# A change to a kernel

A Trainium2 kernel in raw Bass. Each change is traced through the code before it is run; then its result is given, and at the end why.

## The inputs

From the reference program:

~~~python
kernel_name = 'mk_gps_d1_gnn_r32_e59c22'
~~~

The reference program's inputs, by name, type and shape:

~~~text
x: float32 [50000, 256]
src: int32 [50000]
dst: int32 [50000]
edge_attr_64: float32 [50000, 64]
L0_gnn_W_edge: float32 [64, 64]
L0_gnn_W_n2m: float32 [128, 256]
L0_gnn_Wq: float32 [128, 128]
L0_gnn_bq: float32 [128]
L0_gnn_Wk: float32 [128, 128]
L0_gnn_bk: float32 [128]
L0_gnn_Wv: float32 [128, 128]
L0_gnn_bv: float32 [128]
L0_gnn_We: float32 [128, 64]
L0_gnn_Wskip: float32 [128, 128]
L0_gnn_bskip: float32 [128]
L0_gnn_Wbeta: float32 [1, 384]
L0_gnn_W_m2n: float32 [256, 128]
L0_mix_wq: float32 [256, 256]
L0_mix_bq: float32 [256]
L0_mix_wk: float32 [256, 256]
L0_mix_bk: float32 [256]
L0_mix_wv: float32 [256, 256]
L0_mix_bv: float32 [256]
L0_mix_wo: float32 [256, 256]
L0_mix_bo: float32 [256]
L0_ffn_weight: float32 [256, 256]
L0_ffn_bias: float32 [256]
~~~

## The kernel

This version passes the check below. Parts that the changes do not touch are left out, as marked.

~~~python
from contextlib import ExitStack
import concourse.bass as bass
from concourse import mybir
F32 = mybir.dt.float32
F32R = mybir.dt.float32r
BF16 = mybir.dt.bfloat16
I32 = mybir.dt.int32
ALU = mybir.AluOpType
ACT = mybir.ActivationFunctionType
AX_X = mybir.AxisListType.X
P = 128
N, D = 50000, 256
E, R = 50000, 64
C, H = 128, 4
# ... lines 15 to 18 left out
T = 4
U = T * P
NU = -(-N // U)
LAST = N - U
DUP = (NU - 1) * U - LAST
EPS = 1e-5
BIG = 1e30
# ... lines 26 to 31 stand in the diff
class Step:
    def __init__(self, i, k, total, cycle=2, apart=None):
        self.i, self.k, self.total, self.cycle, self.apart = i, k, total, cycle, apart
        self.j = cycle * i + k
        self.s = k % 2
        self.static = isinstance(i, int)
    def slot(self, n):
        return self.k % n
    def back(self, n):
        k = (self.k - n) % self.cycle
        return Step(self.i + (self.k - n - k) // self.cycle, k, self.total, self.cycle, self.apart)
    def ahead(self, n):
        return self.back(-n)
    def wait_count(self, eng, semaphore, value):
        wait = eng.wait_ge(semaphore, value)
        if self.apart is not None:
            wait.then_inc(self.apart, 1)
    def valid(self):
        return not self.static or 0 <= self.j < self.total
    def last(self):
        return self.static and self.j == self.total - 1
    def wait(self, eng, semaphore, per_step=1):
        self.wait_count(eng, semaphore, (self.j + 1) * per_step)
    def wait_free(self, eng, semaphore, per_step=1, slots=2):
        if not self.static or self.j >= slots:
            self.wait_count(eng, semaphore, (self.j - slots + 1) * per_step)
    def wait_dma(self, eng, slot_semaphores, dmas=1):
        n = len(slot_semaphores)
        uses = self.i * (self.cycle // n) + self.k // n + 1
        self.wait_count(eng, slot_semaphores[self.slot(n)], uses * (16 * dmas))
    def wait_dma_free(self, eng, slot_semaphores, dmas=1):
        n = len(slot_semaphores)
        if not self.static or self.j >= n:
            uses = self.i * (self.cycle // n) + self.k // n
            self.wait_count(eng, slot_semaphores[self.slot(n)], uses * (16 * dmas))
def sweep(eng, total, lead, lag, body, cycle=2, apart=None, reach=1):
    head = -(-lead // cycle) * cycle
    end = (total - 1 - reach) // cycle * cycle
    for j in range(head):
        body(Step(j // cycle, j % cycle, total, cycle, apart))
    with eng.Fori(head // cycle, end // cycle) as i:
        for k in range(cycle):
            body(Step(i, k, total, cycle, apart))
    for j in range(end, total + lag):
        body(Step(j // cycle, j % cycle, total, cycle, apart))
# ... lines 77 to 89 left out
        first = LAST if u == NU - 1 else u * U
# ... lines 91 to 94 left out
class Split:
    def __init__(self, t, name, shape):
        self.high, self.low = t.sb(name + "_high", shape, F32R), t.sb(name + "_low", shape, F32R)
    def fill(self, nc, dve, frm, semaphore, done):
        nc.vector.tensor_copy(self.high[:], frm).then_inc(semaphore, 1)
        dve.wait_ge(semaphore, done + 1)
        nc.vector.tensor_tensor(self.low[:], frm, self.high[:], ALU.subtract).then_inc(semaphore, 1)
def split_matmul(nc, out, lhs, rhs, cols, row, start, stop):
    nc.tensor.matmul(out, lhs.low[cols], rhs.high[row], start=start, stop=False)
    nc.tensor.matmul(out, lhs.high[cols], rhs.low[row], start=False, stop=False)
    return nc.tensor.matmul(out, lhs.high[cols], rhs.high[row], start=False, stop=stop)
class Tools:
# ... lines 107 to 109 left out
    def sb(self, name, shape, dt=F32):
        return self.ctx.enter_context(self.nc.sbuf_tensor(name, shape, dt))
    def psum(self, name, shape, dt=F32):
        return self.ctx.enter_context(self.nc.psum_tensor(name, shape, dt))
    def sem(self, name):
        semaphore = self.ctx.enter_context(self.nc.semaphore(name))
# ... lines 116 to 126 left out
    def sems(self, *names):
        return [self.sem(n) for n in names]
    def slots(self, name, n=2):
        return [self.sem(f"{name}{s}") for s in range(n)]
def scatter_positions(nc, K, pos, tiles, semaphore):
    for n in tiles:
        nc.gpsimd.indirect_dma_start(
            out=K.pos_tab[:, :], out_offset=bass.IndirectOffsetOnAxis(ap=pos[:, n:n + 1], axis=0),
            in_=pos[:, T + n:T + n + 1], in_offset=None, bounds_check=N - 1, oob_is_err=False,
            ).then_inc(semaphore, 16)
def setup(nc, A, K):
    with ExitStack() as ctx:
# ... lines 139 to 166 left out
        psB = t.psum("setup_psB", [P, 512])
# ... lines 168 to 170 left out
        psF = t.psum("setup_psF", [P, 512])
        psG = t.psum("setup_psG", [P, 512])
        psH = t.psum("setup_psH", [P, 512])
        weights_in, index_in, edges_filled, const_set, const_done = t.sems(
            "weights_in", "index_in", "edges_filled", "const_set", "const_done")
# ... lines 176 to 183 stand in the diff
            (wedge_nat[:], A["L0_gnn_W_edge"]),
# ... lines 185 to 210 left out
        with nc.Block() as block:
# ... lines 212 to 267 left out
            def _(dve):
# ... lines 269 to 303 left out
                for r in range(1, 3):
                    to = b_sum[:, 1] if r == 1 else K.b_parts[:]
                    dve.wait_ge(parts, 6 + r)
                    nc.vector.scalar_tensor_tensor(out=to, in0=b_part[:, r], scalar=K.ident[0:3, r:r + 1],
                                                   in1=b_sum[:, r - 1], op0=ALU.mult, op1=ALU.add).then_inc(parts, 1)
                K.mixq.fill(nc, dve, mixq[:], split, 0)
                K.mixk.fill(nc, dve, mixk[:], split, 2)
# ... lines 311 to 316 stand in the diff
            def _(pe):
# ... lines 318 to 342 left out
            def _(act):
# ... lines 344 to 351 stand in the diff
def row_of(v):
    return v.rearrange("(a n) -> a n", a=1)
def project(nc, A, K):
    with ExitStack() as ctx:
        t = Tools(nc, ctx)
        xt = [t.sb(f"pj_x{s}", [P, T, D]) for s in range(4)]
        xn = [t.sb(f"pj_xn{s}", [P, T, D]) for s in range(2)]
        bn = [t.sb(f"pj_bn{s}", [P, T, 6]) for s in range(2)]
        mv = [t.sb(f"pj_mv{s}", [P, T, 2]) for s in range(2)]
        ve = [t.sb(f"pj_ve{s}", [P, T]) for s in range(2)]
        mr = [t.sb(f"pj_mr{s}", [P, T, 2]) for s in range(2)]
# ... lines 363 to 365 left out
        pos = [t.sb(f"pj_pos{s}", [P, 2 * T], I32) for s in range(4)]
        psT = [t.psum(f"pj_psT{c}", [P, U]) for c in range(DC)]
        psM = [t.psum(f"pj_psM{s}", [P, U]) for s in range(2)]
        psP = [t.psum(f"pj_psP{n}", [P, 4 * C]) for n in range(T)]
        x_in, tabs_out = t.slots("pj_x_in", 4), t.slots("pj_tabs_out")
        pos_out, pos_done = K.project_pos_out, t.sem("pj_pos_done")
# ... lines 372 to 377 left out
        with nc.Block() as block:
            @block.sync
            def _(sp):
# ... lines 381 to 383 left out
                def body(st):
                    if st.static and st.j == 0:
                        load(st)
                        load(st.ahead(1))
                    if st.ahead(2).valid():
                        load(st.ahead(2))
                    done = st.back(5)
                    if done.valid():
                        done.wait(sp, p_added, T)
                        if done.last():
                            done.back(1).wait_dma(sp, tabs_out, 3)
                        for tab, lo, hi in ((K.kv_tab, 0, 2 * C), (K.q_tab, 2 * C, 3 * C), (K.skip_tab, 3 * C, 4 * C)):
                            sp.dma_start(tiles(tab, done), pr[done.s][:, :, lo:hi]).then_inc(tabs_out[done.s], 16)
# ... lines 397 to 399 left out
            @block.vector
# ... lines 401 to 407 stand in the diff
                        for n in range(T):
                            nc.vector.bn_stats(bn[st.s][:, n, :], xt[st.slot(4)][:, n, :]).then_inc(bn_done, 1)
# ... lines 410 to 435 left out
            def _(pool):
                def body(st):
# ... lines 438 to 447 left out
                    if kept.valid():
                        kept.wait(pool, mr_done)
                        nc.gpsimd.tensor_copy(K.stat_at(kept.j), mr[kept.s][:].rearrange("p t a -> p (t a)")
                                              ).then_inc(stat_done, 1)
# ... lines 452 to 462 stand in the diff
                    if st.valid():
                        st.wait(pe, xn_done, T)
                        if not (st.static and st.j == 0):
# ... lines 466 to 524 left out
        xn = [t.sb(f"at_xn{s}", [P, T, D + 1]) for s in range(6)]
        mr = [t.sb(f"at_mr{s}", [P, T, 2]) for s in range(2)]
        xnT = [Split(t, f"at_xnT{s}", [P, DC, U]) for s in range(2)]
        z1 = [t.sb(f"at_z1{s}", [P, T, D]) for s in range(2)]
        ex = [t.sb(f"at_ex{s}", [P, T, D]) for s in range(2)]
        phi = [t.sb(f"at_phi{s}", [P, T, D]) for s in range(2)]
# ... lines 531 to 606 left out
                def body(st):
                    if st.valid():
                        gather(st)
# ... lines 610 to 892 left out
        psG = t.psum("ro_psG", [P, DC, D])
# ... lines 894 to 948 left out
def aggregate(nc, A, K):
    with ExitStack() as ctx:
        t = Tools(nc, ctx)
        vj = [t.sb(f"ag_vj{s}", [P, T, C]) for s in range(4)]
# ... lines 953 to 959 stand in the diff
        psW = [t.psum(f"ag_psW{s}", [P, U]) for s in range(2)]
        psG = [t.psum(f"ag_psG{s}", [P, U]) for s in range(2)]
        psR = [t.psum(f"ag_psR{s}", [P, T, C]) for s in range(2)]
        vj_in, wg_in, rows_out = t.slots("ag_vj_in", 4), t.slots("ag_wg_in", 4), t.slots("ag_rows_out", 4)
        v_turned, v_copied, w_spread, msg_done, run_done, run_turned, rows_done, pos_done = t.sems(
            "ag_v_turned", "ag_v_copied", "ag_w_spread", "ag_msg_done", "ag_run_done", "ag_run_turned",
            "ag_rows_done", "ag_pos_done")
        pos_out = K.aggregate_pos_out
        with nc.Block() as block:
            @block.sync
            def _(sp):
# ... lines 971 to 978 left out
                def body(st):
                    if st.static and st.j == 0:
                        load(st)
# ... lines 982 to 995 stand in the diff
            def _(pe):
                def body(st):
                    if st.valid():
                        st.wait_dma(pe, vj_in)
                        st.wait_free(pe, v_copied)
# ... lines 1001 to 1019 stand in the diff
                    if st.valid():
# ... lines 1021 to 1065 stand in the diff
    with ExitStack() as ctx:
        t = Tools(nc, ctx)
        def two(name, shape, dt=F32):
            return [t.sb(f"cb_{name}{s}", shape, dt) for s in range(2)]
        def two_split(name, shape):
            return [Split(t, f"cb_{name}{s}", shape) for s in range(2)]
        xt = [t.sb(f"cb_x{s}", [P, HT, D]) for s in range(8)]
        ax = [t.sb(f"cb_ax{s}", [P, HT, 2, C]) for s in range(8)]
        mr, xn = two("mr", [P, HT * 2]), two("xn", [P, HT, D])
        xnT, qnT, xmT = [two_split(n, [P, DC, HT * P]) for n in ("xnT", "qnT", "xmT")]
        qnF = two("qnF", [P, DC, HT * P])
# ... lines 1077 to 1085 stand in the diff
        psN = t.psum("cb_psN", [P, DC, HT * P])
        psO = t.psum("cb_psO", [P, HT * P])
        psF = t.psum("cb_psF", [P, HT, D])
        psM = t.psum("cb_psM", [P, DC, HT * P])
        psY = t.psum("cb_psY", [P, HT, D])
# ... lines 1091 to 1097 stand in the diff
            @block.sync
            def _(sp):
# ... lines 1100 to 1111 left out
                def body(st):
# ... lines 1113 to 1118 left out
                    if done.valid():
                        done.wait(sp, S["y"])
                        if done.static and half_unit(done) == NU - 1:
                            done.back(1).wait_dma(sp, y_out)
                            done.back(2).wait_dma(sp, y_out)
                        sp.dma_start(half_rows(K.out, done), y[done.s][:]).then_inc(y_out[done.s], 16)
                sweep(sp, 2 * NU, 16, 8, body, cycle=8, apart=K.sp_waits)
                for s in range(2):
# ... lines 1127 to 1135 stand in the diff
                        col = st.s * HT + n
                        nc.gpsimd.indirect_dma_start(
                            out=ax[st.slot(8)][:, n, 0, :], out_offset=None, in_=K.run_tab[:, :],
                            in_offset=bass.IndirectOffsetOnAxis(ap=last_edge[st.slot(8) // 2][:, col:col + 1], axis=0),
                            ).then_inc(agg_in[st.slot(8)], 16)
# ... lines 1141 to 1165 stand in the diff
                        dif_of.wait_dma(pool, agg_in, HT)
                        dif_of.wait_free(pool, S["o"])
# ... lines 1168 to 1180 stand in the diff
            @block.vector
# ... lines 1182 to 1202 stand in the diff
                        d.wait_free(dve, S["xm"], HT, slots=4)
                        nc.vector.tensor_tensor(x1[d.slot(4)][:], xt[d.slot(8)][:], psF[:], ALU.add).then_inc(S["x1"], 1)
                    if e.valid():
                        e.wait(dve, S["Y"])
# ... lines 1207 to 1217 left out
                    if d.valid():
                        d.wait(dve, S["x1"])
                        for n in range(HT):
                            nc.vector.bn_stats(bn[d.s][:, n, :], x1[d.slot(4)][:, n, :]).then_inc(S["bn"], 1)
                    if a.valid():
                        a.wait(dve, S["phi"])
                        nc.vector.tensor_tensor(pk[a.s][:], psQ[a.s][:], rowwise(K.ksum[:], [P, HT, D]), ALU.mult
# ... lines 1225 to 1258 stand in the diff
                        nc.vector.tensor_tensor(qn[a.s][:].rearrange("p t (h d) -> p t h d", h=MH),
                                                psQ[a.s][:].rearrange("p t (h d) -> p t h d", h=MH),
                                                rn[a.s][:].rearrange("p t (h a) -> p t h a", a=1)
                                                .to_broadcast([P, HT, MH, MC]), ALU.mult).then_inc(S["qn"], 1)
                sweep(dve, 2 * NU, 8, 8, body, cycle=8)
            @block.tensor
            def _(pe):
                def turn(ps, tile, st):
                    for c in range(DC):
                        for n in range(HT):
                            mm = nc.tensor.transpose(ps[:, c, n * P:(n + 1) * P], tile[:, n, c * P:(c + 1) * P],
                                                     K.ident[:])
                    return mm
                def bias(to, row):
                    nc.tensor.matmul(to, K.ones3[:], K.b_parts[:, row, :], start=True, stop=False)
                def not_first(st):
                    return not (st.static and st.j == 0)
                def body(st):
                    q, b, f, m, e = st.back(1), st.back(3), st.back(4), st.back(6), st.back(7)
                    if st.valid():
                        st.wait(pe, S["xn"], HT)
# ... lines 1280 to 1290 stand in the diff
                        for n in range(HT):
                            bias(psQ[q.s][:, n, :], 0)
                            for c in range(DC):
                                mm = split_matmul(nc, psQ[q.s][:, n, :], xnT[q.s], K.mixq,
# ... lines 1295 to 1300 stand in the diff
                            pe.wait_ge(S["Nh"], b.j)
# ... lines 1302 to 1314 stand in the diff
                            bias(psF[:, n, :], 1)
                            for c in range(DC):
# ... lines 1317 to 1324 stand in the diff
                        if not_first(e):
# ... lines 1326 to 1332 left out
                        mm.then_inc(S["Y"], 1)
                sweep(pe, 2 * NU, 8, 7, body, cycle=8)
# ... lines 1335 to 1340 stand in the diff
                    for n in range(HT):
                        nc.scalar.activation(xn[st.s][:, n, :], xt[st.slot(8)][:, n, :], ACT.Identity,
                                             scale=mr[st.s][:, 2 * n:2 * n + 1], bias=mr[st.s][:, 2 * n + 1:2 * n + 2]
                                             ).then_inc(S["xn"], 1)
                def body(st):
# ... lines 1346 to 1348 left out
                    if st.valid():
                        st.wait(act, S["T"])
# ... lines 1351 to 1361 stand in the diff
                        nc.scalar.activation(ex[a.s][:], psQ[a.s][:], ACT.Exp, bias=K.minus_one[:]).then_inc(S["ex"], 1)
# ... lines 1363 to 1368 stand in the diff
                        b.wait_free(act, S["Nl"])
# ... lines 1370 to 1376 stand in the diff
                        d.wait(act, S["rs"])
                        d.wait(act, S["sh"])
                        d.wait_free(act, S["M"])
                        for n in range(HT):
# ... lines 1381 to 1386 stand in the diff
        t = Tools(nc, ctx)
        self.out = out
        self.pool_waits, self.dve_waits, self.pe_waits, self.sp_waits = t.sems(
            "pool_waits", "dve_waits", "pe_waits", "sp_waits")
        self.project_pos_out, self.aggregate_pos_out = t.slots("pj_pos_out", 4), t.slots("ag_pos_out", 4)
        self.kv_in, self.qd_in, self.agg_in = t.slots("at_kv_in", 6), t.slots("at_qd_in", 6), t.slots("cb_agg_in", 8)
# ... lines 1393 to 1399 left out
        self.ident = t.sb("ident", [P, P])
# ... lines 1401 to 1411 left out
        self.b_parts = t.sb("b_parts", [3, 3, D], BF16)
# ... lines 1413 to 1419 stand in the diff
        self.src_cols, self.dst_cols = [t.sb(n, [P, NU, T], I32) for n in ("src_cols", "dst_cols")]
        self.pos_cols = t.sb("pos_cols", [P, NU, 2 * T], I32)
        self.same = t.sb("same", [NU, U + 1])
        self.pen = t.sb("pen", [NU, U + 1])
        self.stat = t.sb("stat", [P, NU, T * 2])
        self.M = t.sb("M", [P, DC, D + 1])
# ... lines 1426 to 1431 left out
    def stat_half(self, st):
        half = slice(st.s * T, (st.s + 1) * T)
        if st.static:
            return self.stat[:, half_unit(st), half]
        return self.stat[:, bass.ds(half_unit(st), 1), half].rearrange("p a b -> p (a b)")
    def cols_at(self, cols, j):
        if isinstance(j, int):
            return cols[:, j, :]
        return cols[:, bass.ds(j, 1), :].rearrange("p a b -> p (a b)")
# ... lines 1441 to 1443 left out
        K = Kept(nc, ctx, out)
# ... lines 1445 to 1461 left out
~~~

## The check

Each version is built for the chip and then run in the instruction-level simulator with its race detector on. The run must end, and the outputs must be finite and agree with the reference within bounds. A version can fail by a data race, a semaphore race, a deadlock, NaN or inf, wrong values, a read of memory that it has not written, or a refusal by the build. The simulator fills memory that was never written with NaN and refuses most reads of bytes that still belong to an earlier tile. The race detector takes semaphore waits and drains, with what follows from them, as order. Queue order serves between TensorE's matmuls and transposes, except in the row-tile case below; on another engine it does not order a compute instruction's write after an earlier compute instruction's read, whatever the distance. It also counts as data races, when nothing orders them, two engines on one PSUM bank and 32-partition quadrant, reads included; two matmuls from different row tiles of one tiling mode into one bank and quadrant; and two Pool instructions in which different Q7 cores both read or both write the same 16 partitions, the cores being counted from each operand's start partition. A wait on an engine's compute instruction covers its earlier compute instructions. Most reads of SBUF or PSUM bytes last written under another tensor's name are refused, padding included.

## Change 1, to the kernel above

~~~diff
--- before.py
+++ after.py
@@ -26,6 +26,7 @@
 SCALE = float(HC) ** -0.5
 WR = 3 * H + 1
 POS_ROWS = 125
+EARLY = 3
 NOWHERE = 1 << 20
 assert N % POS_ROWS == 0
 assert N == E and C == P and NU <= P and DUP % T == 0
@@ -176,8 +177,8 @@
         weights_turned, weT_ready, edgeT_ready, cols_turned, rows_turned = t.sems(
             "weights_turned", "weT_ready", "edgeT_ready", "cols_turned", "rows_turned")
         vec, dst_ready, rows_ready, parts = t.sems("setup_vec", "dst_ready", "rows_ready", "bias_parts")
-        sel_set, split, fills_set, edge_set, fills_out = t.sems(
-            "sel_set", "weights_split", "fills_set", "edge_set", "fills_out")
+        sel_set, split, fills_set, edge_set, fills_out, n2m_copied = t.sems(
+            "sel_set", "weights_split", "fills_set", "edge_set", "fills_out", "n2m_copied")
         loads = [
             (n2m_nat[:], A["L0_gnn_W_n2m"]),
             (we_nat[:], A["L0_gnn_We"]),
@@ -311,6 +312,8 @@
                 dve.wait_ge(weights_turned, 4)
                 K.kvqsT.fill(nc, dve, psA[:], split, 4)
                 K.ffnT.fill(nc, dve, psC[:].rearrange("p (c o) -> p c o", c=DC), split, 6)
+                dve.wait_ge(n2m_copied, 1)
+                K.m2nT.fill(nc, dve, psB[:, D:2 * D], split, 8)
                 nc.vector.tensor_tensor(K.gate_w[:, 0, :], wbeta[:, 0, :], wbeta[:, 2, :], ALU.add)
                 nc.vector.tensor_tensor(K.gate_w[:, 1, :], wbeta[:, 1, :], wbeta[:, 2, :], ALU.subtract)
             @block.tensor
@@ -344,8 +347,7 @@
                 act.wait_ge(weights_turned, 1)
                 nc.scalar.copy(weT[:], psD[0:R, 0:C]).then_inc(weT_ready, 1)
                 act.wait_ge(weights_turned, 4)
-                nc.scalar.copy(K.n2mT[:].rearrange("p c m -> p (c m)"), psB[:, 0:D])
-                nc.scalar.copy(K.m2nT[:], psB[:, D:2 * D])
+                nc.scalar.copy(K.n2mT[:].rearrange("p c m -> p (c m)"), psB[:, 0:D]).then_inc(n2m_copied, 1)
                 act.wait_ge(edgeT_ready, 1)
                 nc.scalar.copy(K.edgeT[:], psH[0:R, 0:C])
         t.clear()
@@ -401,7 +403,7 @@
             def _(dve):
                 def body(st):
                     if st.valid():
-                        st.wait_dma_free(dve, pos_out, T // 2)
+                        st.wait_dma_free(dve, pos_out, EARLY)
                         nc.vector.tensor_copy(pos[st.slot(4)][:], K.cols_at(K.pos_cols, st.j)).then_inc(pos_done, 1)
                         st.wait_dma(dve, x_in)
                         st.wait_free(dve, mv_done, T)
@@ -452,11 +454,11 @@
                     if st.valid():
                         st.wait(pool, pos_done)
                         if st.last():
-                            st.back(1).wait_dma(pool, pos_out, T // 2)
-                        scatter_positions(nc, K, pos[st.slot(4)], range(T // 2), pos_out[st.slot(4)])
+                            st.back(1).wait_dma(pool, pos_out, EARLY)
+                        scatter_positions(nc, K, pos[st.slot(4)], range(EARLY), pos_out[st.slot(4)])
                 sweep(pool, NU, 2, 1, body, cycle=4, apart=K.pool_waits)
                 for s in range(4):
-                    pool.wait_ge(pos_out[s], 16 * (T // 2) * len(range(s, NU, 4)))
+                    pool.wait_ge(pos_out[s], 16 * EARLY * len(range(s, NU, 4)))
             @block.tensor
             def _(pe):
                 def body(st):
@@ -953,7 +955,7 @@
         wg = [t.sb(f"ag_wg{s}", [WR, U], BF16) for s in range(4)]
         vT = [t.sb(f"ag_vT{s}", [P, U]) for s in range(2)]
         msg = [t.sb(f"ag_msg{s}", [P, U]) for s in range(2)]
-        run = [t.sb(f"ag_run{s}", [P, U]) for s in range(2)]
+        run = [t.sb(f"ag_run{s}", [P, U]) for s in range(4)]
         rows = [t.sb(f"ag_rows{s}", [P, T, C]) for s in range(4)]
         pos = [t.sb(f"ag_pos{s}", [P, 2 * T], I32) for s in range(4)]
         psV = [t.psum(f"ag_psV{s}", [P, U]) for s in range(2)]
@@ -982,14 +984,14 @@
                         load(st.ahead(1))
                     if st.ahead(2).valid():
                         load(st.ahead(2))
-                    done = st.back(3)
+                    done = st.back(4)
                     if done.valid():
                         done.wait(sp, rows_done)
                         if done.last():
                             done.back(1).wait_dma(sp, rows_out)
                         sp.dma_start(unit_rows(K.run_tab, done).rearrange("(t p) d -> p t d", p=P),
                                      rows[done.slot(4)][:]).then_inc(rows_out[done.slot(4)], 16)
-                sweep(sp, NU, 4, 3, body, cycle=4, reach=2)
+                sweep(sp, NU, 4, 4, body, cycle=4, reach=2)
                 for s in range(4):
                     sp.wait_ge(rows_out[s], 16 * len(range(s, NU, 4)))
             @block.tensor
@@ -1001,19 +1003,20 @@
                         for n in range(T):
                             mm = nc.tensor.transpose(psV[st.s][:, n * P:(n + 1) * P], vj[st.slot(4)][:, n, :], K.ident[:])
                         mm.then_inc(v_turned, 1)
+                    late = st.back(3)
+                    if late.valid():
+                        late.wait(pe, run_done)
+                        late.wait_free(pe, rows_done)
+                        for n in range(T):
+                            mm = nc.tensor.transpose(psR[late.s][:, n, :], run[late.slot(4)][:, n * P:(n + 1) * P], K.ident[:])
+                        mm.then_inc(run_turned, 1)
+                    if st.valid():
                         st.wait_dma(pe, wg_in)
                         st.wait_free(pe, run_done)
                         nc.tensor.matmul(psW[st.s][:], K.sel_w[:], wg[st.slot(4)][:], start=True, stop=True)
                         nc.tensor.matmul(psG[st.s][:], K.sel_m[:], wg[st.slot(4)][:], start=True, stop=True
                                          ).then_inc(w_spread, 1)
-                    late = st.back(2)
-                    if late.valid():
-                        late.wait(pe, run_done)
-                        late.wait_free(pe, rows_done)
-                        for n in range(T):
-                            mm = nc.tensor.transpose(psR[late.s][:, n, :], run[late.s][:, n * P:(n + 1) * P], K.ident[:])
-                        mm.then_inc(run_turned, 1)
-                sweep(pe, NU, 4, 2, body, cycle=4)
+                sweep(pe, NU, 4, 3, body, cycle=4)
             @block.scalar
             def _(act):
                 def body(st):
@@ -1021,45 +1024,51 @@
                         st.wait(act, v_turned)
                         st.wait_free(act, msg_done)
                         nc.scalar.copy(vT[st.s][:], psV[st.s][:]).then_inc(v_copied, 1)
-                    late = st.back(2)
+                    late = st.back(3)
                     if late.valid():
                         late.wait(act, run_turned)
                         late.wait_dma_free(act, rows_out)
                         nc.scalar.copy(rows[late.slot(4)][:], psR[late.s][:]).then_inc(rows_done, 1)
-                sweep(act, NU, 4, 2, body, cycle=4)
+                sweep(act, NU, 4, 3, body, cycle=4)
             @block.vector
             def _(dve):
-                def body(st):
-                    if st.valid():
-                        st.wait_dma_free(dve, pos_out, T // 2)
-                        nc.vector.tensor_copy(pos[st.slot(4)][:], K.cols_at(K.pos_cols, st.j)).then_inc(pos_done, 1)
-                        st.wait(dve, v_copied)
-                        st.wait(dve, w_spread)
-                        st.wait_free(dve, run_done)
-                        nc.vector.tensor_tensor(msg[st.s][:], vT[st.s][:], psW[st.s][:], ALU.mult).then_inc(msg_done, 1)
+                def position(st):
+                    st.wait_dma_free(dve, pos_out, T - EARLY)
+                    nc.vector.tensor_copy(pos[st.slot(4)][:], K.cols_at(K.pos_cols, st.j)).then_inc(pos_done, 1)
+                def body(st):
+                    if st.static and st.j == 0:
+                        position(st)
+                        position(st.ahead(1))
+                    if st.ahead(2).valid():
+                        position(st.ahead(2))
                     mid = st.back(1)
                     if mid.valid():
                         mid.wait(dve, msg_done)
-                        mid.wait_free(dve, run_turned)
+                        mid.wait_free(dve, run_turned, slots=4)
                         if mid.static and mid.j == 0:
                             first = 0.0
                         else:
                             dve.wait_ge(run_done, mid.j)
                             col = U - DUP if mid.last() else U
-                            first = run[1 - mid.s][:, col - 1:col]
-                        nc.vector.tensor_tensor_scan(run[mid.s][:], psG[mid.s][:], msg[mid.s][:], first,
+                            first = run[mid.back(1).slot(4)][:, col - 1:col]
+                        nc.vector.tensor_tensor_scan(run[mid.slot(4)][:], psG[mid.s][:], msg[mid.s][:], first,
                                                      ALU.mult, ALU.add).then_inc(run_done, 1)
+                    if st.valid():
+                        st.wait(dve, v_copied)
+                        st.wait(dve, w_spread)
+                        st.wait_free(dve, run_done)
+                        nc.vector.tensor_tensor(msg[st.s][:], vT[st.s][:], psW[st.s][:], ALU.mult).then_inc(msg_done, 1)
                 sweep(dve, NU, 4, 1, body, cycle=4)
             @block.gpsimd
             def _(pool):
                 def body(st):
                     st.wait(pool, pos_done)
                     if st.last():
-                        st.back(1).wait_dma(pool, pos_out, T // 2)
-                    scatter_positions(nc, K, pos[st.slot(4)], range(T // 2, T), pos_out[st.slot(4)])
+                        st.back(1).wait_dma(pool, pos_out, T - EARLY)
+                    scatter_positions(nc, K, pos[st.slot(4)], range(EARLY, T), pos_out[st.slot(4)])
                 sweep(pool, NU, 2, 0, body, cycle=4, apart=K.pool_waits)
                 for s in range(4):
-                    pool.wait_ge(pos_out[s], 16 * (T // 2) * len(range(s, NU, 4)))
+                    pool.wait_ge(pos_out[s], 16 * (T - EARLY) * len(range(s, NU, 4)))
         t.clear()
 def combine(nc, A, K):
     HT = 2
@@ -1077,9 +1086,11 @@
         ex, pk, qn = two("ex", [P, HT, D]), two("pk", [P, HT, D]), two("qn", [P, HT, D])
         nrm, rn = two("nrm", [P, HT, MH]), two("rn", [P, HT, MH])
         gp, gs, ge, beta = two("gp", [P, HT, 2 * C]), two("gs", [P, HT]), two("ge", [P, HT]), two("beta", [P, HT])
-        dif, o, oT = two("dif", [P, HT, C]), two("o", [P, HT, C]), two("oT", [P, HT * P])
+        dif, o = two("dif", [P, HT, C]), two("o", [P, HT, C])
+        oT, oF = two_split("oT", [P, HT * P]), two("oF", [P, HT * P])
         x1 = [t.sb(f"cb_x1{s}", [P, HT, D]) for s in range(4)]
         bn, mv, ve, sh = two("bn", [P, HT, 6]), two("mv", [P, HT, 2]), two("ve", [P, HT]), two("sh", [P, HT])
+        nm = two("nm", [P, HT])
         rs, xm, y = two("rs", [P, HT]), two("xm", [P, HT, D]), two("y", [P, HT, D])
         psT = t.psum("cb_psT", [P, DC, HT * P])
         psQ = [t.psum(f"cb_psQ{s}", [P, HT, D]) for s in range(2)]
@@ -1091,7 +1102,7 @@
         last_edge = [t.sb(f"cb_last_edge{s}", [P, T], I32) for s in range(4)]
         x_in, skip_in, agg_in = t.slots("cb_x_in", 8), t.slots("cb_skip_in", 8), K.agg_in
         edge_in, y_out = t.slots("cb_edge_in", 4), t.slots("cb_y_out")
-        names = ("mr xn T Th Tl q ex phi pk nrm nre rn qn N Nc Nh Nl gs ge gb beta dif db o O Oc F x1 bn mv ve rs sh "
+        names = ("mr xn T Th Tl q ex phi pk nrm nre rn qn N Nc Nh Nl gs ge gb beta dif db o O Oc Oh Ol F x1 bn mv ve nm rs sh "
                  "xm M Mh Ml Y y").split()
         S = {n: t.sem("cb_" + n) for n in names}
         with nc.Block() as block:
@@ -1127,9 +1138,6 @@
                     sp.wait_ge(y_out[s], 16 * NU)
             @block.gpsimd
             def _(pool):
-                def stat(st):
-                    st.wait_free(pool, S["xn"], HT)
-                    nc.gpsimd.tensor_copy(mr[st.s][:], K.stat_half(st)).then_inc(S["mr"], 1)
                 def gather(st):
                     unit_of(st).wait_dma(pool, edge_in)
                     for n in range(HT):
@@ -1141,25 +1149,29 @@
                 def body(st):
                     a, b, d = st.back(2), st.back(3), st.back(5)
                     if st.static and st.j == 0:
-                        stat(st)
                         gather(st)
                     if st.ahead(1).valid():
-                        stat(st.ahead(1))
                         st.ahead(1).wait_free(pool, S["gs"], HT, slots=8)
                         gather(st.ahead(1))
                     if d.valid():
                         d.wait(pool, S["mv"], HT)
                         nc.gpsimd.tensor_scalar(ve[d.s][:], mv[d.s][:, :, 1], EPS, None, ALU.add).then_inc(S["ve"], 1)
+                        nc.gpsimd.tensor_scalar(nm[d.s][:], mv[d.s][:, :, 0], -1.0, None, ALU.mult).then_inc(S["nm"], 1)
                         d.wait(pool, S["ve"])
                         d.wait_free(pool, S["xm"], HT)
-                        d.wait_free(pool, S["sh"])
                         nc.gpsimd.tensor_tensor(rs[d.s][:], ve[d.s][:], K.neg_half[:, 0:HT], ALU.pow
                                                 ).then_inc(S["rs"], 1)
+                        d.wait(pool, S["nm"])
+                        d.wait(pool, S["rs"])
+                        nc.gpsimd.tensor_tensor(sh[d.s][:], nm[d.s][:], rs[d.s][:], ALU.mult).then_inc(S["sh"], 1)
                     if b.valid():
                         b.wait(pool, S["Nh"])
                         b.wait_free(pool, S["F"])
                         nc.gpsimd.tensor_tensor(qnT[b.s].low[:], qnF[b.s][:], qnT[b.s].high[:], ALU.subtract
                                                 ).then_inc(S["Nl"], 1)
+                        b.wait(pool, S["Oh"])
+                        nc.gpsimd.tensor_tensor(oT[b.s].low[:], oF[b.s][:], oT[b.s].high[:], ALU.subtract
+                                                ).then_inc(S["Ol"], 1)
                     dif_of = st.back(1)
                     if dif_of.valid():
                         dif_of.wait_dma(pool, skip_in)
@@ -1168,13 +1180,8 @@
                         nc.gpsimd.tensor_tensor(dif[dif_of.s][:], ax[dif_of.slot(8)][:, :, 1, :],
                                                 ax[dif_of.slot(8)][:, :, 0, :], ALU.subtract).then_inc(S["dif"], 1)
                     if a.valid():
-                        a.wait(pool, S["beta"])
-                        a.wait(pool, S["dif"])
+                        a.wait(pool, S["db"], HT)
                         a.wait_free(pool, S["O"])
-                        nc.gpsimd.tensor_tensor(dif[a.s][:], dif[a.s][:],
-                                                beta[a.s][:].rearrange("p (t c) -> p t c", c=1)
-                                                .to_broadcast([P, HT, C]), ALU.mult).then_inc(S["db"], 1)
-                        a.wait(pool, S["db"])
                         nc.gpsimd.tensor_tensor(o[a.s][:], dif[a.s][:], ax[a.slot(8)][:, :, 0, :], ALU.add
                                                 ).then_inc(S["o"], 1)
                 sweep(pool, 2 * NU, 8, 5, body, cycle=8, apart=K.pool_waits)
@@ -1182,21 +1189,20 @@
             def _(dve):
                 def rowwise(tile, shape):
                     return tile.rearrange("p (a d) -> p a d", a=1).to_broadcast(shape)
-                def body(st):
-                    g = st.back(1)
+                def gate(st, n):
+                    if n == 0:
+                        st.wait_dma(dve, skip_in)
+                        st.wait_dma(dve, agg_in, HT)
+                        st.wait_free(dve, S["ge"])
+                    nc.vector.tensor_tensor_reduce(
+                        out=gp[st.s][:, n, :], in0=ax[st.slot(8)][:, n, :, :].rearrange("p a c -> p (a c)"),
+                        in1=K.gate_w[:].rearrange("p a c -> p (a c)"), scale=1.0, scalar=0.0,
+                        op0=ALU.mult, op1=ALU.add, accum_out=gs[st.s][:, n:n + 1]).then_inc(S["gs"], 1)
+                def body(st):
                     a = st.back(2)
                     d = st.back(5)
                     m = st.back(6)
                     e = st.back(8)
-                    if g.valid():
-                        g.wait_dma(dve, skip_in)
-                        g.wait_dma(dve, agg_in, HT)
-                        g.wait_free(dve, S["ge"])
-                        for n in range(HT):
-                            nc.vector.tensor_tensor_reduce(
-                                out=gp[g.s][:, n, :], in0=ax[g.slot(8)][:, n, :, :].rearrange("p a c -> p (a c)"),
-                                in1=K.gate_w[:].rearrange("p a c -> p (a c)"), scale=1.0, scalar=0.0,
-                                op0=ALU.mult, op1=ALU.add, accum_out=gs[g.s][:, n:n + 1]).then_inc(S["gs"], 1)
                     if d.valid():
                         d.wait(dve, S["F"])
                         d.wait_free(dve, S["y"], slots=4)
@@ -1225,34 +1231,34 @@
                                                 ).then_inc(S["pk"], 1)
                     if d.valid():
                         d.wait_free(dve, S["ve"])
-                        d.wait_free(dve, S["sh"])
+                        d.wait_free(dve, S["nm"])
                         dve.wait_ge(S["bn"], (d.j + 1) * HT).then_inc(K.dve_waits, 1)
                         for n in range(HT):
                             nc.vector.bn_aggr(mv[d.s][:, n, :], bn[d.s][:, n, :]).then_inc(S["mv"], 1)
-                    if m.valid():
-                        m.wait(dve, S["Mh"])
-                        m.wait_free(dve, S["Y"])
-                        nc.vector.tensor_tensor(xmT[m.s].low[:], psM[:], xmT[m.s].high[:], ALU.subtract
-                                                ).then_inc(S["Ml"], 1)
                     if a.valid():
                         a.wait(dve, S["pk"])
                         nc.vector.tensor_reduce(nrm[a.s][:], pk[a.s][:].rearrange("p t (h d) -> p t h d", h=MH),
                                                 AX_X, ALU.add).then_inc(S["nrm"], 1)
                         a.wait(dve, S["ge"])
                         nc.vector.tensor_scalar(ge[a.s][:], ge[a.s][:], 1.0, None, ALU.add).then_inc(S["gb"], 1)
+                    if st.valid():
+                        gate(st, 0)
+                    if a.valid():
                         a.wait(dve, S["nrm"])
                         nc.vector.tensor_scalar(nrm[a.s][:], nrm[a.s][:], 1e-6, None, ALU.add).then_inc(S["nre"], 1)
                         a.wait(dve, S["gb"])
-                        a.wait_free(dve, S["o"])
+                        a.wait_free(dve, S["db"], HT)
                         nc.vector.reciprocal(beta[a.s][:], ge[a.s][:]).then_inc(S["beta"], 1)
+                    if st.valid():
+                        gate(st, 1)
+                    if a.valid():
                         a.wait(dve, S["nre"])
                         nc.vector.reciprocal(rn[a.s][:], nrm[a.s][:]).then_inc(S["rn"], 1)
-                    if d.valid():
-                        d.wait(dve, S["rs"])
-                        d.wait_free(dve, S["xm"], HT)
-                        nc.vector.scalar_tensor_tensor(out=sh[d.s][:], in0=mv[d.s][:, :, 0], scalar=-1.0,
-                                                       in1=rs[d.s][:], op0=ALU.mult, op1=ALU.mult
-                                                       ).then_inc(S["sh"], 1)
+                    if m.valid():
+                        m.wait(dve, S["Mh"])
+                        m.wait_free(dve, S["Y"])
+                        nc.vector.tensor_tensor(xmT[m.s].low[:], psM[:], xmT[m.s].high[:], ALU.subtract
+                                                ).then_inc(S["Ml"], 1)
                     if a.valid():
                         a.wait(dve, S["rn"])
                         a.wait_free(dve, S["N"])
@@ -1280,11 +1286,6 @@
                         if not_first(st):
                             pe.wait_ge(S["Tl"], st.j)
                         turn(psT, xn[st.s], st).then_inc(S["T"], 1)
-                    if m.valid():
-                        m.wait(pe, S["xm"], HT)
-                        if not_first(m):
-                            pe.wait_ge(S["Ml"], m.j)
-                        turn(psM, xm[m.s], m).then_inc(S["M"], 1)
                     if q.valid():
                         q.wait(pe, S["Tl"])
                         q.wait_free(pe, S["qn"])
@@ -1295,6 +1296,11 @@
                                                   (slice(None), c, slice(n * P, (n + 1) * P)), (slice(None), c),
                                                   start=False, stop=(c == DC - 1))
                         mm.then_inc(S["q"], 1)
+                    if m.valid():
+                        m.wait(pe, S["xm"], HT)
+                        if not_first(m):
+                            pe.wait_ge(S["Ml"], m.j)
+                        turn(psM, xm[m.s], m).then_inc(S["M"], 1)
                     if b.valid():
                         b.wait(pe, S["qn"])
                         if not_first(b):
@@ -1302,13 +1308,13 @@
                         turn(psN, qn[b.s], b).then_inc(S["N"], 1)
                         b.wait(pe, S["o"])
                         if not_first(b):
-                            pe.wait_ge(S["Oc"], b.j)
+                            pe.wait_ge(S["Oh"], b.j)
                         for n in range(HT):
                             mm = nc.tensor.transpose(psO[:, n * P:(n + 1) * P], o[b.s][:, n, :], K.ident[:])
                         mm.then_inc(S["O"], 1)
                     if f.valid():
                         f.wait(pe, S["Nl"])
-                        f.wait(pe, S["Oc"])
+                        f.wait(pe, S["Ol"])
                         if not_first(f):
                             pe.wait_ge(S["x1"], f.j)
                         for n in range(HT):
@@ -1317,8 +1323,9 @@
                                 split_matmul(nc, psF[:, n, :], qnT[f.s], K.G,
                                              (slice(None), c, slice(n * P, (n + 1) * P)), (slice(None), c),
                                              start=False, stop=False)
-                            mm = nc.tensor.matmul(psF[:, n, :], oT[f.s][:, n * P:(n + 1) * P], K.m2nT[:],
-                                                  start=False, stop=True)
+                            mm = split_matmul(nc, psF[:, n, :], oT[f.s], K.m2nT,
+                                              (slice(None), slice(n * P, (n + 1) * P)), slice(None),
+                                              start=False, stop=True)
                         mm.then_inc(S["F"], 1)
                     if e.valid():
                         e.wait(pe, S["Ml"])
@@ -1335,6 +1342,8 @@
             @block.scalar
             def _(act):
                 def normalise(st):
+                    st.wait_free(act, S["xn"], HT)
+                    nc.scalar.copy(mr[st.s][:], K.stat_half(st)).then_inc(S["mr"], 1)
                     st.wait_dma(act, x_in)
                     st.wait(act, S["mr"])
                     st.wait_free(act, S["T"])
@@ -1351,11 +1360,6 @@
                         st.wait_free(act, S["q"])
                         st.wait_free(act, S["Tl"])
                         nc.scalar.copy(xnT[st.s].high[:], psT[:]).then_inc(S["Th"], 1)
-                    if m.valid():
-                        m.wait(act, S["M"])
-                        m.wait_free(act, S["Y"])
-                        m.wait_free(act, S["Ml"])
-                        nc.scalar.copy(xmT[m.s].high[:], psM[:]).then_inc(S["Mh"], 1)
                     if a.valid():
                         a.wait(act, S["q"])
                         a.wait_free(act, S["phi"])
@@ -1363,6 +1367,11 @@
                         a.wait(act, S["gs"], HT)
                         a.wait_free(act, S["beta"])
                         nc.scalar.activation(ge[a.s][:], gs[a.s][:], ACT.Exp, scale=-1.0).then_inc(S["ge"], 1)
+                    if m.valid():
+                        m.wait(act, S["M"])
+                        m.wait_free(act, S["Y"])
+                        m.wait_free(act, S["Ml"])
+                        nc.scalar.copy(xmT[m.s].high[:], psM[:]).then_inc(S["Mh"], 1)
                     if b.valid():
                         b.wait(act, S["N"])
                         b.wait_free(act, S["F"])
@@ -1370,7 +1379,9 @@
                         nc.scalar.copy(qnF[b.s][:], psN[:]).then_inc(S["Nc"], 1)
                         nc.scalar.copy(qnT[b.s].high[:], psN[:]).then_inc(S["Nh"], 1)
                         b.wait(act, S["O"])
-                        nc.scalar.copy(oT[b.s][:], psO[:]).then_inc(S["Oc"], 1)
+                        b.wait_free(act, S["Ol"])
+                        nc.scalar.copy(oF[b.s][:], psO[:]).then_inc(S["Oc"], 1)
+                        nc.scalar.copy(oT[b.s].high[:], psO[:]).then_inc(S["Oh"], 1)
                     if st.ahead(1).valid():
                         normalise(st.ahead(1))
                     if d.valid():
@@ -1381,6 +1392,13 @@
                             nc.scalar.activation(xm[d.s][:, n, :], x1[d.slot(4)][:, n, :], ACT.Identity,
                                                  scale=rs[d.s][:, n:n + 1], bias=sh[d.s][:, n:n + 1]
                                                  ).then_inc(S["xm"], 1)
+                    c = st.back(2)
+                    if c.valid():
+                        c.wait(act, S["beta"])
+                        c.wait(act, S["dif"])
+                        for n in range(HT):
+                            nc.scalar.activation(dif[c.s][:, n, :], dif[c.s][:, n, :], ACT.Copy,
+                                                 scale=beta[c.s][:, n:n + 1]).then_inc(S["db"], 1)
                 sweep(act, 2 * NU, 8, 6, body, cycle=8)
 class Kept:
     def __init__(self, nc, ctx, out):
@@ -1413,7 +1431,7 @@
         self.ones3 = t.sb("ones3", [3, P], BF16)
         self.kvqsT = Split(t, "kvqsT", [P, 4 * C])
         self.n2mT = t.sb("n2mT", [P, DC, C])
-        self.m2nT = t.sb("m2nT", [P, D])
+        self.m2nT = Split(t, "m2nT", [P, D])
         self.ffnT = Split(t, "ffnT", [P, DC, D])
         self.edgeT = t.sb("edgeT", [R, C])
         self.gate_w = t.sb("gate_w", [P, 2, C])
~~~

### Trace

1. Hunks in order.
- `EARLY = 3`; new semaphore `n2m_copied`.
- setup: DVE fills the Split `K.m2nT` from `psB[:, D:2*D]` after `n2m_copied`; ACT's m2nT copy goes.
- project: scatter columns 0..2; `pos_out` counts use `EARLY`.
- aggregate: `run` gets 4 slots; SP lag 4; PE and ACT `late` become `back(3)`; DVE gets `position` two steps ahead and runs the scan before `msg`; Pool scatters column 3.
- combine: `oT` Split, `oF`, `nm`, semaphores Oh, Ol, nm; `stat` moves from Pool to ACT; `sh` from DVE to Pool; `dif*beta` from Pool to ACT; `gate` moves to `st` and is interleaved; the M stages are reordered; psF takes a `split_matmul` on `oT`.

2. Setup. Do ACT and DVE meet on psB's bank? ACT reads `psB[:, 0:D]` and increments `n2m_copied`; DVE waits on it before `fill`. `split` stands at 8 after four fills, so `fill` waits for 9. Closed.

3. Position counts. Project gives 48 per slot use, aggregate 16; waits and final counts agree. Columns 0..2 and 3 cover T = 4.

4. Aggregate loop bounds on DVE. NU = 98, head 4, reach 1, `end = 96//4*4 = 96`. The dynamic loop covers j = 4..95, where `valid()` is always true. j = 95 issues `position(97)`, the last valid unit; static j = 96 has `ahead(2)` = 98, invalid. Count: positions 0 and 1, then 2..97, in total 98. Unit 97 uses `cols_at` with a dynamic index in range. `mid` = 97 comes at static j = 98, so `last()` holds. `position(j+2)` waits for the scatter of j-2, which needs only `pos_done`. No cycle.

5. Aggregate `run`. PE step j: transpose V(j), late(j-3) waiting `run_done >= j-2`, then matmuls waiting `run_done >= j-1` (scan j-2 done, freeing psG and, through `mid.wait(dve, msg_done)`, psW). DVE issues scan(j-2) in its step j-1, ahead of msg(j-1). Scan(m) waits `run_turned >= m-3`, the transpose of m-4, issued at PE step m-1. Slot m%4 was also read by scan(m-3) as `first`; `run_done >= m` covers it. With head 4, j = 4 has late = 1, whose `wait_free` value is 0 in the dynamic form: harmless. SP head 4 gives done = 0 at j = 4. SP end = 95//4*4 = 92; done = 97 at static j = 101. The load waits are left out. The printed part closes.

6. `mr` on ACT. The copy for step j waits `xn >= (j-1)*HT`, the readers of j-2; the activations wait `mr`. Both orders are held by semaphores.

7. `gate` at st, buffer `gs`. The write of `gs[j%2]` waits `ge >= j-1`, which is ACT's ge(j-2), issued in ACT step j. DVE already waited on it just above through `a.wait(dve, S["ge"])`. ge(j-2) needs gs(j-2), from DVE step j-2. No cycle. `gate(st, 1)` writes column 1 under the same earlier wait.

8. `gp[j%2]` is rewritten by DVE every two steps; `ge >= j-1` follows from `gs >= (j-1)*HT`, which orders the write after gate(j-2).

9. `ax` slot reuse. Pool's `gather(j+1)` waits `gs` for j-7, and overwrites `ax[:, n, 0, :]`, which Pool's dif(j-7) and o(j-7) read. o(j-7) was issued at Pool step j-5; Pool step j-3 waited `a.wait_free(pool, S["O"])` for a = j-5, which is O(j-7), and that follows o(j-7). Ordered. SP's skip load waits (lines 1100 to 1118) are left out. Whether they leaned on `gs` timing cannot be read.

10. `ge` buffer. ACT writes ge(a) after `beta >= a-1`, the last reader of a-2. DVE's beta(a) waits `db >= (a-1)*HT`, ACT's read of beta(a-2), issued at the end of ACT step a. Closed.

11. `dif`. Pool writes dif(x) after `o >= x-1`; o(x-2) waited db(x-2). ACT scales in place after `beta` and `dif`. Pool's o(a) waits `db >= (a+1)*HT`. Is there a cycle in step j? Pool step j ends waiting db(j-2), the last instruction of ACT step j. Before it ACT runs xm(j-5), needing rs and sh(j-5) from the start of Pool step j, and Nh/Oh(j-3). Pool's Nl(j-3) and Ol(j-3) come before its db wait. O(j-3) on PE step j needs o(j-3), from Pool step j-1. dif(j-2) comes from Pool step j-1. beta(j-2) comes from DVE step j, after mv(j-5), pk and ge(j-2). DVE's x1(j-5) needs F(j-5), PE step j-1, which needs Nl and Ol(j-4+... ): PE step j-1 has f = j-5, needing Ol(j-5) from Pool step j-2. All dependencies point backward.

12. Reordered M. ACT step j: Th(j), ex(j-2), ge(j-2), Mh(j-6). PE step j: T(j), q(j-1), M(j-6), N, O, F, Y(j-7). M(j-6) waits xm(j-6) (ACT step j-1) and Ml(j-7) (DVE step j-1). q(j-1) waits Tl(j-1) and qn(j-3); qn(j-3) closes DVE step j-1, after Ml(j-7), which needs Mh(j-7) from ACT step j-1 and Y(j-9). DVE's Ml(j-6) precedes qn(j-2), which PE needs only in step j+1. The Tl instruction is in the left-out lines 1207 to 1217. psM: ACT reads, then DVE after `Mh`, then PE after `Ml`. Serial.

13. `nm`, `sh`, `rs` on Pool. nm(d) overwrites the buffer read by sh(d-2) on Pool, and is issued before `d.wait_free(pool, S["xm"], HT)`. Does an earlier wait cover sh(d-2)? At step d-1 Pool waited `xm` for d-3 only. The wait `d.wait(pool, S["mv"], HT)` covers DVE up to bn_aggr(d). DVE step j waited `ve`, `nm` of d-2, and before x1 `xm` with slots=4, that is d-4. The waits on `ve` and `nm` of d-2 do not reach sh(d-2), since Pool issues sh after nm. Pool's own waits at step d-1 on `ve`, `nm`, `rs` of d-1 are waits on later Pool compute instructions than sh(d-2), and a wait on an engine's compute instruction covers its earlier compute instructions. Closed by `d.wait(pool, S["rs"])` of step d-1. The same wait covers ve(d) against rs(d-2), and rs(d) against sh(d-2), replacing the removed `wait_free(sh)`. sh(d) follows `wait_free(xm)`.

14. `mv`. bn_aggr(d) waits ve and nm of d-2, now its only readers. Pool operands are SBUF, start at partition 0.

15. `oT`/`oF`. ACT writes after `O`, `wait_free(F)` and `wait_free(Ol)`. Pool's low write waits `Oh` (covering the earlier `oF` copy) and F(b-2). PE's F waits `Ol`; psO is rewritten after `Oh >= b.j`. `Oc` is incremented with no waiter. Float32r outputs from ACT and Pool match the forms used for `qnT`. Shapes: lhs `[P, 128]`, rhs `[P, 256]`.

16. ACT `Copy` with a pointer `scale`. The Trainium skill, "ScalarE activation tables: per-element evaluation and per-set limits", states that scale may be a per-partition SBUF pointer whichever table is read, yet also that Copy gets special operand handling in the back end. `beta` is fp32 `[P,1]` and no pointer bias is passed; a residual risk of refusal remains.

17. Resources. Four more semaphores; the total cannot be formed. SBUF growth in combine is 4 KiB plus 1 KiB per partition; PSUM is unchanged.

18. Weighing. No printed line shows a certain fault. The riskiest new access is Pool's `nm` write, closed by the previous step's `d.wait(pool, S["rs"])`. Remaining risks are a race through SP's unseen waits and a build refusal of the scaled Copy. The forecast is a pass.

Verdict before the run: it passes the check (chance of passing: 66 in 100).

### Result

The version passed the check.

## Why change 1 passed

A near version failed with a data race:

~~~text
PsumBankConflict: PSUM bank conflict (core 0): DVE READ(setup_psB) and the earlier Activation READ(setup_psB) both use PSUM bank 1, partitions 0-31, and nothing orders them: the earlier instruction is Activation instruction #2 and engine DVE is only synchronized with Activation instructions through #0.
Prior Instruction I-222 : ACT TensorCopy wait:S[weights_turned]>=4 out=[dt.float32@n2mT_set:[[256, 128], [1, 256]]] in=[dt.float32@setup_psB_set:[[512, 128], [1, 256]]] 
Current Instruction I-180 : DVE TensorCopy out=[dt.float32r@m2nT_high_set:[[256, 128], [1, 256]]] in=[dt.float32@setup_psB_set+256:[[512, 128], [1, 256]]]  update:S[weights_split]++1
~~~

From that version to this one (the hunks that bear on the fault; 14 others are left out):

~~~diff
--- before.py
+++ after.py
@@ -177,6 +178,6 @@
             "weights_turned", "weT_ready", "edgeT_ready", "cols_turned", "rows_turned")
         vec, dst_ready, rows_ready, parts = t.sems("setup_vec", "dst_ready", "rows_ready", "bias_parts")
-        sel_set, split, fills_set, edge_set, fills_out = t.sems(
-            "sel_set", "weights_split", "fills_set", "edge_set", "fills_out")
+        sel_set, split, fills_set, edge_set, fills_out, n2m_copied = t.sems(
+            "sel_set", "weights_split", "fills_set", "edge_set", "fills_out", "n2m_copied")
         loads = [
             (n2m_nat[:], A["L0_gnn_W_n2m"]),
@@ -312,4 +313,5 @@
                 K.kvqsT.fill(nc, dve, psA[:], split, 4)
                 K.ffnT.fill(nc, dve, psC[:].rearrange("p (c o) -> p c o", c=DC), split, 6)
+                dve.wait_ge(n2m_copied, 1)
                 K.m2nT.fill(nc, dve, psB[:, D:2 * D], split, 8)
                 nc.vector.tensor_tensor(K.gate_w[:, 0, :], wbeta[:, 0, :], wbeta[:, 2, :], ALU.add)
@@ -346,5 +348,5 @@
                 nc.scalar.copy(weT[:], psD[0:R, 0:C]).then_inc(weT_ready, 1)
                 act.wait_ge(weights_turned, 4)
-                nc.scalar.copy(K.n2mT[:].rearrange("p c m -> p (c m)"), psB[:, 0:D])
+                nc.scalar.copy(K.n2mT[:].rearrange("p c m -> p (c m)"), psB[:, 0:D]).then_inc(n2m_copied, 1)
                 act.wait_ge(edgeT_ready, 1)
                 nc.scalar.copy(K.edgeT[:], psH[0:R, 0:C])
~~~

The most fragile new access is in setup. `psB = t.psum("setup_psB", [P, 512])` is 512 fp32, one whole PSUM bank. The change gives it two readers on two engines: ScalarE copies `psB[:, 0:D]` into `K.n2mT`, and VectorE runs `K.m2nT.fill(nc, dve, psB[:, D:2 * D], split, 8)`. Both start after `weights_turned >= 4`, which orders them after TensorE but not against each other.

The deciding rule is stated by the check and by the Trainium skill, "PSUM — Partial Sum Buffer": two engines on one bank and quadrant collide, read against read and at disjoint columns included.

Two lines keep it right: `.then_inc(n2m_copied, 1)` on the ScalarE copy and `dve.wait_ge(n2m_copied, 1)` ahead of `fill`.

The near version lacked both. Its message names I-222, the ScalarE read of `setup_psB` into `n2mT`, and I-180, the VectorE read at `setup_psB_set+256` into `m2nT_high`, in bank 1, with nothing ordering them. Before the change both halves were copied by ScalarE alone, so these two reads came from one engine.

In combine, `dif`, `nm`, `oF` and `oT` are held by waits such as `a.wait(pool, S["db"], HT)` and `f.wait(pe, S["Ol"])`. The simulator pass settles nothing about the chip; not run there.

The trace in hindsight. Step 2 decided it: the `n2m_copied` wait closes the bank conflict that the near version hit. Step 18 named Pool's `nm` write as riskiest instead.

No step of the trace is shown false by the printed lines. Step 5 is right in saying "j = 4 has late = 1, whose `wait_free` value is 0". `late` is `Step(0, 1)` with a dynamic index, and `(1 - 2 + 1)` is 0, so that holds. Step 17's count also holds, though it is loosely placed: "growth in combine is 4 KiB plus 1 KiB". Each `[P, 256]` fp32 tile is 1 KiB; `oT` goes from 2 to 4 tiles and `oF` adds 2, giving 4 KiB plus small `nm`; the 1 KiB is the second tile of `K.m2nT`, which is allocated in `Kept` rather than in `combine`. The step did not count the two extra `[P, U]` fp32 `run` tiles in aggregate, another 4 KiB per partition there.

Steps 5, 9 and 12 rested on left-out lines. The pass settles step 9's race doubt and step 16's refusal doubt.

To carry over. When one of several reads of a PSUM tensor moves to another engine, check whether the reads share a bank and quadrant; disjoint columns and read-only access still need to be ordered between the two engines, by semaphore waits and drains or what follows from them.
